# A change to a kernel

A Trainium2 kernel in raw Bass. Each change is traced through the code before it is run; then its result is given, and at the end why.

## The inputs

From the reference program:

~~~python
kernel_name = 'mk_decoder_preln_d2_seqx_r4_6f22cf'
~~~

The reference program's inputs, by name, type and shape:

~~~text
x: float32 [2, 512, 512]
ctx_2048: float32 [2, 1024, 512]
L0_attn_W_in: float32 [2048, 512]
L0_attn_conv_w: float32 [1024, 1024]
L0_attn_W_x: float32 [160, 1024]
L0_attn_W_dt: float32 [1024, 128]
L0_attn_b_dt: float32 [1024]
L0_attn_D: float32 [1024]
L0_attn_W_out: float32 [512, 1024]
L0_xattn_wq: float32 [512, 512]
L0_xattn_bq: float32 [512]
L0_xattn_wkv: float32 [1024, 512]
L0_xattn_bkv: float32 [1024]
L0_xattn_wp: float32 [512, 512]
L0_xattn_bp: float32 [512]
L0_ffn_sw1: float32 [256, 512]
L0_ffn_swg: float32 [256, 512]
L0_ffn_sw2: float32 [512, 256]
L0_ffn_rw1: float32 [16, 256, 128]
L0_ffn_rwg: float32 [16, 256, 128]
L0_ffn_rw2: float32 [16, 128, 256]
L0_ffn_Wg: float32 [16, 512]
L0_ffn_Wdown: float32 [128, 512]
L0_ffn_Wup: float32 [512, 128]
L0_ffn_biases: float32 [16]
L1_attn_qkv_w: float32 [6144, 512]
L1_attn_out_w: float32 [512, 2048]
L1_attn_gate_w: float32 [2048, 512]
L1_attn_norm_w: float32 [2048]
L1_xattn_Wq: float32 [512, 512]
L1_xattn_Wg: float32 [512, 512]
L1_xattn_bg: float32 [512]
L1_xattn_Wkv: float32 [1024, 512]
L1_xattn_Wo: float32 [512, 512]
L1_ffn_gate_w: float32 [2048, 512]
L1_ffn_up_w: float32 [2048, 512]
L1_ffn_down_w: float32 [512, 2048]
~~~

## The kernel

This version passes the check below. Parts that the changes do not touch are left out, as marked.

~~~python
import numpy as np
import concourse.bass as bass
from concourse import mybir
F32 = mybir.dt.float32
BF16 = mybir.dt.bfloat16
U32 = mybir.dt.uint32
F32R = mybir.dt.float32r
ALU = mybir.AluOpType
ACT = mybir.ActivationFunctionType
AX = mybir.AxisListType
P = 128
TOK, DM = 1024, 512
TT, KD = TOK // P, DM // P
BANK = 512
CTX = 2048
# ... lines 16 to 71 left out
def layernorm_dve(c, tag, aggr_done, rstd_done, normed):
# ... lines 73 to 82 left out
    for t in range(TT):
        nc.vector.tensor_scalar(c.xn[:, t, :], c.x[:, t, :], c.mv[:, t, 0:1], c.rstd[:, t:t + 1],
                                ALU.subtract, ALU.mult).then_inc(normed, 1)
class TileNorm:
# ... lines 87 to 102 left out
    def scale_dve(self, dve, t):
        c, nc = self.c, self.c.nc
        dve.wait_ge(self.rstd_done, t + 1)
        nc.vector.tensor_scalar(c.xn[:, t, :], c.x[:, t, :], c.mv[:, t, 0:1], c.rstd[:, t:t + 1],
                                ALU.subtract, ALU.mult).then_inc(self.normed, 1)
# ... lines 108 to 141 left out
def turn_and_split(c, tag, high, low, norm=None):
    nc = c.nc
    turned, high_done, low_done = c.sem(f"{tag}_turned"), c.sem(f"{tag}_high_done"), c.sem(f"{tag}_low_done")
    def tile_of(part, t):
        return part[:, :, t * P:(t + 1) * P]
    with nc.Block() as block:
# ... lines 148 to 152 left out
        def _(dve):
            if norm:
                layernorm_dve(c, tag, *norm)
            for t in range(TT):
                dve.wait_ge(high_done, t + 1)
                nc.vector.tensor_tensor(tile_of(low, t), c.ps[:, t, :].rearrange("p (k t) -> p k t", k=KD),
                                        tile_of(high, t).bitcast(F32), ALU.subtract).then_inc(low_done, 1)
# ... lines 160 to 201 left out
def mixer(c):
# ... lines 203 to 206 left out
    def parts(name, shape, high_at, low_at):
# ... lines 208 to 210 left out
    winx_parts = parts("winx", [P, KI, DM], 100, 116)
    conv_parts = parts("conv", [P, 2, KI, BANK], 132, 164)
    wp_parts = parts("wp", [P, KD, INTER], 52, 68)
    winzT = c.at("a_winzT", [P, KD, INTER], F32, 84)
    winz_parts = parts("winz", [P, KD, INTER], 100, 116)
    woutT = c.at("a_woutT", [P, KI, DM], F32, 132)
    wout_parts = parts("wout", [P, KI, DM], 148, 164)
    g_parts = parts("g", [P, KI, BANK], 84, 132)
    sz = c.at("a_sz", [P, 2, BANK], F32, 180)
    g = c.at("a_g", [P, 2, BANK], F32, 184)
    x_parts = parts("x", [P, KD, TOK], 16, 188)
# ... lines 222 to 236 left out
    with nc.Block() as block:
# ... lines 238 to 276 left out
        def _(dve):
            for i, (_, src, dst) in enumerate(SPLITS):
                dve.wait_ge(high, i + 1)
                nc.vector.tensor_tensor(dst[1], src, dst[0].bitcast(F32), ALU.subtract).then_inc(low, 1)
# ... lines 281 to 283 left out
            for j in range(2 * KD):
                n, m = j // KD, j % KD
                dve.wait_ge(fused_high, j + 1)
                nc.vector.tensor_tensor(wp_parts[1][:, m, n * BANK:(n + 1) * BANK], c.ps[:, j, :],
                                        wp_parts[0][:, m, n * BANK:(n + 1) * BANK].bitcast(F32), ALU.subtract).then_inc(fused_low, 1)
# ... lines 289 to 293 left out
    JOBS = [(n, m) for n in range(HALVES) for m in range(KI)]
# ... lines 295 to 304 left out
    with nc.Block() as block:
# ... lines 306 to 385 left out
        def _(dve):
            for half in range(2):
                col = slice(half * BANK, (half + 1) * BANK)
                dve.wait_ge(wz_high, half + 1)
                nc.vector.tensor_tensor(winz_parts[1][:, :, col], winzT[:, :, col], winz_parts[0][:, :, col].bitcast(F32),
                                        ALU.subtract).then_inc(wz_low, 1)
            dve.wait_ge(wo_high, 1)
            nc.vector.tensor_tensor(wout_parts[1][:], woutT[:], wout_parts[0][:].bitcast(F32), ALU.subtract).then_inc(wo_low, 1)
            dve.wait_ge(wo_low, 1)
            dve.wait_ge(in_d, 16)
            for j, (n, m) in enumerate(JOBS):
# ... lines 397 to 403 left out
                nc.vector.tensor_tensor(g_parts[1][:, m, :], g[:, j % 2, :], g_parts[0][:, m, :].bitcast(F32),
                                        ALU.subtract).then_inc(g_low, 1)
# ... lines 406 to 426 left out
                def low_start(i):
                    dve.wait_ge(b_high, i + 1)
                    _, src, dst = B_SPLITS[i]
                    nc.vector.tensor_tensor(dst[1], src, dst[0].bitcast(F32), ALU.subtract).then_inc(b_low, 1)
# ... lines 431 to 445 left out
def int8_rows(c, tag, src, ints, scale, n, start=None):
# ... lines 447 to 461 left out
class TokenNorm:
# ... lines 463 to 482 left out
    def scale_dve(self, dve, t, group):
        c = self.c
        dve.wait_ge(self.rstd_done, group)
        c.nc.vector.tensor_scalar(c.xn[:, t, :], c.x[:, t, :], c.mv[:, t, 0:1], c.rstd[:, t:t + 1],
                                  ALU.subtract, ALU.mult).then_inc(self.normed, 1)
# ... lines 488 to 501 left out
def cross_attention(c):
    nc, start = c.nc, c.start
    H, DH, KEYS = 16, 32, 1024
    KT = KEYS // P
    KF = c.at("b_KF", [P, KD, CTX], F32, 52)
    V = c.at("b_V", [P, CTX // P, H, DH], F32, 84)
    wk_parts, wv_parts, bv, bq, bk, sx = start.wk_parts, start.wv_parts, start.bv, start.bq, start.bk, start.sx
    wq = c.at("b_wq", [P, KD, DM], F32, 100)
    wp = c.at("b_wp", [P, KD, DM], F32, 108)
    wqT = c.at("b_wqT", [P, KD, DM], BF16, 132)
    wq_int = c.at("b_wq_int", [P, KD, DM], BF16, 136)
    wp_int = c.at("b_wp_int", [P, KD, DM], BF16, 140)
    sx_row = c.at("b_sx_row", [P, TOK], F32, 144)
    xq = c.at("b_xq", [P, TT, DM], BF16, 148)
    xqF = c.at("b_xqF", [P, KD, TOK], BF16, 156)
    q_raw = c.at("b_q_raw", [P, 2, BANK], F32, 164)
    ctxT = c.at("b_ctxT", [P, 2, KD, CHUNK], F32, 168)
    ctx_parts = [c.at("b_ctx_high", [P, 2, KD, CHUNK], F32R, 32), c.at("b_ctx_low", [P, 2, KD, CHUNK], F32R, 40)]
    qF = c.at("b_qF", [P, KD, TOK], F32, 16)
    o = c.at("b_o", [P, TT, DM], F32, 32)
    bp = c.at("b_bp", [P, DM], F32, 46)
    kS = [c.at(f"b_kS{i}", [P, 4, KEYS], F32R, kb) for i, kb in enumerate((132, 116))]
    qS = [c.at(f"b_qS{i}", [P, 4, BANK], F32R, kb) for i, kb in enumerate((148, 168))]
    k_parts = c.at("b_k_parts", [P, 2, KEYS], F32R, 156)
    q_parts = c.at("b_q_parts", [P, 2, BANK], F32R, 164)
    wpT = c.at("b_wpT", [P, KD, DM], BF16, 176)
    pr = c.at("b_pr", [P, 8, BANK], F32, 180)
    swp_row = c.at("b_swp_row", [P, DM], F32, 196)
    oT = c.at("b_oT", [P, BANK], F32, 198)
    VS = c.at("b_VS", [P, 4, KT * (DH + 1) + DH], F32, 200)
    nm_parts = c.at("b_nm_parts", [16, 2, 2, P], F32R, 204.75)
    nm = c.at("b_nm", [P, 2, 16], F32, 206.75)
    oinv = c.at("b_oinv", [P, 2, 4, 2], F32, 206.875)
    mark = c.at("b_mark", [1, 1], F32, 206.9375)
    last_max = c.at("b_last_max", [P, TT // 2], F32, 207)
    so_inv = c.at("b_so_inv", [P, TT], F32, 207.0625)
    oq = c.at("b_oq", [P, TT, DM], BF16, 84)
    oqF = c.at("b_oqF", [P, KD, TOK], BF16, 92)
    tmp = [c.at("b_tmp", [P, 2, DM], F32, 76), c.at("b_tmp_late", [P, 2, DM], F32, 128)]
    swq = c.at("b_swq", [P, KD], F32, 50.25)
    swp = c.at("b_swp", [P, KD], F32, 50.3125)
    so = c.at("b_so", [P, TT], F32, 50.375)
    NC = CTX // CHUNK
    PER = CHUNK // P
    in_wq, in_wp, in_bp = c.sem("b_in_wq"), c.sem("b_in_wp"), c.sem("b_in_bp")
    in_ctx = [c.sem(f"b_in_ctx{slot}") for slot in range(2)]
    ctx_high, ctx_low = c.sem("b_ctx_high"), c.sem("b_ctx_low")
    k_done, k_moved, v_done, v_moved = (c.sem(f"b_{n}") for n in ("k_done", "k_moved", "v_done", "v_moved"))
    x_max, x_scaled, x_rounded, x_int = (c.sem(f"b_{n}") for n in ("x_max", "x_scaled", "x_rounded", "x_int"))
    wq_ready, wp_ready = c.sem("b_wq_ready"), c.sem("b_wp_ready")
    turned, turned_act, turned_dve = c.sem("b_turned"), c.sem("b_turned_act"), c.sem("b_turned_dve")
    spread, spread_moved = c.sem("b_spread"), c.sem("b_spread_moved")
    scales_ready = c.sem("b_scales_ready")
    q_done, q_scaled, q_ready = c.sem("b_q_done"), c.sem("b_q_scaled"), c.sem("b_q_ready")
    first_norm = TokenNorm(c, "b_ln")
    SOURCES = ([(xq, xqF, t) for t in range(TT)] + [(wq_int, wqT, m) for m in range(KD)]
               + [(wp_int, wpT, m) for m in range(KD)])
    X_TURNS = TT + KD
    def turn_target(j):
        _, dst, m = SOURCES[j]
        return dst[:, :, m * P:(m + 1) * P]
    def turned_bank(j):
        return c.ps[:, j % 4, 0:BANK // 2].bitcast(BF16).rearrange("p (k t) -> p k t", k=KD)
    def context_parts(n):
        return [x[:, n % 2] for x in (start.ctx_parts if n < 2 else ctx_parts)]
    GROUPS = [(b, f) for b in range(2) for f in range(KD)]
    NG, QT = len(GROUPS), BANK // P
    UNITS = 4 * QT
    PAIRS = 2 * NG
    TILES, NT = 4 * KT, 4 * KT * NG
    TURNS_PER = 2 * KT // 4
    NSS = PAIRS * TURNS_PER
    RING, BANKS = 8, 3
    VW, VPAD = DH + 1, 2 * DH
    in_st = [[c.sem(f"b_in_st{i}{h}") for h in range(4)] for i in range(2)]
    in_rows = [c.sem(f"b_in_rows{i}") for i in range(2)]
    split_done, split_low, v_ready = c.sem("b_split_done"), c.sem("b_split_low"), c.sem("b_v_ready")
    job_done, job_read = c.sem("b_job_done"), c.sem("b_job_read")
    nm_split, ones_set, vones_set = (c.sem(f"b_{n}") for n in ("nm_split", "ones_set", "vones_set"))
    st_done, exp_done, av_done = (c.sem(f"b_{n}") for n in ("st_done", "exp_done", "av_done"))
    o_moved, inv_done = c.sem("b_o_moved"), c.sem("b_inv_done")
    SLOTS = 2 * TURNS_PER * 2
# ... lines 584 to 596 stand in the diff
        if g == 4 and 11 <= slot % SLOTS < 15:
            JOBS.append(("oturn", slot % SLOTS - 11, 0))
        if slot in range(4 * SLOTS + 14, 4 * SLOTS + 22, 2):
            JOBS.append(("oproj", (slot - 4 * SLOTS - 14) // 2, 0))
        if g == 6 and 5 <= slot % SLOTS < 9:
            JOBS.append(("xturn", slot % SLOTS - 5, 0))
        JOBS_AT.append(range(here, len(JOBS)))
    LAST_PAIR = len(JOBS) - 1
    STEPS_AT = {4 * SLOTS + at: step for at, step in
                [(4 + t, ("maxima", t)) for t in range(4)] + [(8, ("scales", 0))] + [(9 + t, ("rounded", t)) for t in range(4)]
                + [(15 + 2 * t, ("residual", t)) for t in range(4)] + [(23 + t, ("stats", t)) for t in range(4)]
                + [(27, ("variance", 0))] + [(34 + t, ("normed", t)) for t in range(4)]
                + [(60 + t, ("most", 4 + t)) for t in range(4)]
                + [(24 + 2 * t - 4 * SLOTS, ("bias", t)) for t in range(TT)]}
    head = c.head = ExpertsHead(c)
    biased = c.sem("b_biased")
    o_max, o_scaled, o_rounded = c.sem("b_o_max"), c.sem("b_o_scaled"), c.sem("b_o_rounded")
    added, stats_done, aggr_done, var_done, rstd_done, normed = (
        c.sem(f"c_ln_{n}") for n in ("added", "stats_done", "aggr_done", "var_done", "rstd_done", "normed"))
    oturned, oturned_moved, out_done, out_scaled, xturned, x_moved = (
        c.sem(f"b_{n}") for n in ("oturned", "oturned_moved", "out_done", "out_scaled", "xturned", "x_moved"))
    def token_rows(t):
        return slice(t * P, (t + 1) * P)
    def as_bf16(bank):
        return c.ps[:, bank, 0:BANK // 2].bitcast(BF16).rearrange("p (k t) -> p k t", k=KD)
    def tile_of(n):
        ss, i = n // 4, n % 4
        return ss // TURNS_PER, 2 * (ss % TURNS_PER) + i // 2, i % 2
    def split_rows(sp, g, h):
        s_, rows = g % 2, slice(h * DH, (h + 1) * DH)
        for place, part in enumerate((0, 0, 1)):
            sp.dma_start(kS[s_][place * DH:(place + 1) * DH, h, :].bitcast(F32),
                         k_parts[rows, part, :].bitcast(F32)).then_inc(in_st[s_][h], 16)
        for place, part in enumerate((0, 1, 0)):
            sp.dma_start(qS[s_][place * DH:(place + 1) * DH, h, :].bitcast(F32),
                         q_parts[rows, part, :].bitcast(F32)).then_inc(in_st[s_][h], 16)
    def maxima_rows(sp, g):
        s_ = g % 2
        sp.wait_ge(nm_split, 2 * (g + 1))
        for part in range(2):
            for h in range(4):
                sp.dma_start(qS[s_][96 + part:97 + part, h, :].bitcast(F32),
                             nm_parts[h * QT:(h + 1) * QT, s_, part, :].bitcast(F32)).then_inc(in_rows[s_], 16)
    def maximum_pe(pe, j):
        _, g, u = JOBS[j]
        h, t, s_, banks = u // QT, u % QT, g % 2, 2 * (j % 2)
        if t == 0:
            pe.wait_ge(in_st[s_][h], 96 * (g // 2 + 1))
        for n in range(2):
            last = nc.tensor.matmul(c.ps[:, banks + n, :], qS[s_][0:96, h, t * P:(t + 1) * P],
                                    kS[s_][0:96, h, n * BANK:(n + 1) * BANK], start=True, stop=True)
        return last
    def turn_maxima_pe(pe, j):
        _, g, _ = JOBS[j]
        pe.wait_ge(job_read, JOBS.index(("max", g, UNITS - 1)) + 1)
        return nc.tensor.transpose(c.ps[0:16, 2 * (j % 2), 0:P], nm[:, g % 2, :], c.ident[:])
    def maximum_dve(j):
        _, g, u = JOBS[j]
        banks = 2 * (j % 2)
        nc.vector.tensor_reduce(nm[:, g % 2, u:u + 1], c.ps[:, banks:banks + 2, :], AX.XY, ALU.max,
                                negate=True).then_inc(job_read, 1)
    def turn_maxima_dve(dve, j):
        _, g, _ = JOBS[j]
        moved = c.ps[0:16, 2 * (j % 2), 0:P]
        if g >= 2:
            dve.wait_ge(in_rows[g % 2], 128 * (g // 2))
        nc.vector.tensor_copy(nm_parts[:, g % 2, 0, :], moved).then_inc(nm_split, 1)
        dve.wait_ge(nm_split, 2 * g + 1)
        nc.vector.tensor_tensor(nm_parts[:, g % 2, 1, :], moved, nm_parts[:, g % 2, 0, :].bitcast(F32),
# ... lines 666 to 671 stand in the diff
        @block.sync
        def _(sp):
            ctx = tiled(c.dram["ctxT"])
            def context(n):
                if n >= 4:
                    sp.wait_ge(ctx_low, n - 3)
                sp.dma_start(ctxT[:, n % 2], ctx[:, :, n * CHUNK:(n + 1) * CHUNK]).then_inc(in_ctx[n % 2], 16)
            context(2)
            sp.dma_start(wq[:], tiled(c.dram["b_wq"])).then_inc(in_wq, 16)
            context(3)
# ... lines 682 to 695 stand in the diff
        def _(pe):
            def keys(n, m):
                j = n * KD + m
                if n >= 2:
                    pe.wait_ge(ctx_low, n - 1)
                if j >= 2:
                    pe.wait_ge(k_moved, j - 1)
                for k in range(KD):
                    last = product_of_parts(nc, c.ps[:, 4 + j % 2, 0:CHUNK], [w[:, k, m * P:(m + 1) * P] for w in wk_parts],
                                            [x[:, k, :] for x in context_parts(n)], k == 0, k == KD - 1)
                last.then_inc(k_done, 1)
            def values(n, i):
                j = n * PER + i
                if j >= 2:
                    pe.wait_ge(v_moved, j - 1)
                for k in range(KD):
                    last = product_of_parts(nc, c.ps[:, 6 + j % 2, :], [x[:, k, i * P:(i + 1) * P] for x in context_parts(n)],
                                            [w[:, k, :] for w in wv_parts], k == 0, k == KD - 1)
                last.then_inc(v_done, 1)
            def turn(j):
                src, _, m = SOURCES[j]
                if j < TT:
                    pe.wait_ge(x_int, j + 1)
                else:
                    pe.wait_ge(wq_ready if j < X_TURNS else wp_ready, 1)
                if j >= 4 and j % 2 == 0:
                    pe.wait_ge(turned_act, (j - 4) // 2 + 1)
                elif j >= 4:
                    pe.wait_ge(turned_dve, (j - 4) // 2 + 1)
                for k in range(KD):
                    last = nc.tensor.transpose(turned_bank(j)[:, k, :], src[:, m, k * P:(k + 1) * P], c.identb[:])
                last.then_inc(turned, 1)
            def first_job(j):
                if j >= 2:
                    pe.wait_ge(job_read, j - 1)
                last = maximum_pe(pe, j) if JOBS[j][0] == "max" else turn_maxima_pe(pe, j)
                last.then_inc(job_done, 1)
            for n in range(4):
                for m in range(KD):
                    keys(n, m)
                for i in range(PER):
                    values(n, i)
                if n == 1:
                    for j in range(X_TURNS):
                        turn(j)
                    pe.wait_ge(turned_act, X_TURNS // 2)
                    pe.wait_ge(turned_dve, X_TURNS // 2)
                    for t in range(TT):
                        last = nc.tensor.matmul(c.ps[:, t // 4, t % 4 * P:(t % 4 + 1) * P],
                                                sx[:, t:t + 1].to_broadcast([P, P]), c.ident[:], start=True, stop=True)
                    last.then_inc(spread, 1)
                if n == 2:
                    pe.wait_ge(spread_moved, 1)
                    for j in range(QJOBS):
                        n_, m = j // KD, j % KD
                        if j >= 4:
                            pe.wait_ge(q_scaled, j - 3)
                        for k in range(KD):
                            last = nc.tensor.matmul(c.ps[:, j % 4, :], wqT[:, k, m * P:(m + 1) * P],
                                                    xqF[:, k, n_ * BANK:(n_ + 1) * BANK], start=k == 0, stop=k == KD - 1)
                        last.then_inc(q_done, 1)
                    pe.wait_ge(q_scaled, QJOBS)
                    for j in range(X_TURNS, len(SOURCES)):
                        turn(j)
            pe.wait_ge(turned_act, len(SOURCES) // 2)
            pe.wait_ge(turned_dve, len(SOURCES) // 2)
            for n in range(4, NC):
                units = [(keys, m) for m in range(KD)] + [(values, i) for i in range(PER)]
                jobs = list(FIRST_AT[n])
                for at, (product, i) in enumerate(units):
                    product(n, i)
                    if len(units) - at <= len(jobs) or (n == 7 and jobs and at != 2):
                        first_job(jobs.pop(0))
        @block.scalar
        def _(act):
            def high_context(n):
                act.wait_ge(in_ctx[n % 2], 16 * (n // 2))
                if n < 4:
                    act.wait_ge(x_int, TT)
                else:
                    act.wait_ge(v_done, (n - 1) * PER)
                nc.scalar.activation(ctx_parts[0][:, n % 2], ctxT[:, n % 2], ACT.Copy).then_inc(ctx_high, 1)
            def move_keys(n):
                for m in range(KD):
                    j = n * KD + m
                    act.wait_ge(k_done, j + 1)
                    nc.scalar.activation(KF[:, m, n * CHUNK:(n + 1) * CHUNK], c.ps[:, 4 + j % 2, 0:CHUNK], ACT.Identity,
                                         bias=bk[:, m:m + 1]).then_inc(k_moved, 1)
            def move_turned(first, last):
                for j in range(first, last, 2):
                    act.wait_ge(turned, j + 1)
                    nc.scalar.activation(turn_target(j), turned_bank(j), ACT.Copy).then_inc(turned_act, 1)
            move_keys(0)
            high_context(2)
            move_keys(1)
            high_context(3)
            move_turned(0, X_TURNS)
            act.wait_ge(spread, 1)
            nc.scalar.activation(sx_row[:].rearrange("p (a n) -> p a n", a=2), c.ps[:, 0:2, :], ACT.Copy).then_inc(spread_moved, 1)
            move_keys(2)
            high_context(4)
            act.wait_ge(scales_ready, 2)
            for j in range(QJOBS):
                n, m = j // KD, j % KD
                act.wait_ge(q_scaled, j + 1)
                nc.scalar.activation(qF[:, m, n * BANK:(n + 1) * BANK], q_raw[:, j % 2, :], ACT.Identity,
                                     bias=bq[:, m:m + 1]).then_inc(q_ready, 1)
            move_turned(X_TURNS, len(SOURCES))
            move_keys(3)
            act.wait_ge(k_moved, 4 * KD)
            act.wait_ge(q_ready, QJOBS)
# ... lines 807 to 818 stand in the diff
                dve.wait_ge(ctx_high, n - 1)
                nc.vector.tensor_tensor(ctx_parts[1][:, n % 2], ctxT[:, n % 2], ctx_parts[0][:, n % 2].bitcast(F32),
                                        ALU.subtract).then_inc(ctx_low, 1)
            def move_value(n, i):
                j = n * PER + i
                dve.wait_ge(v_done, j + 1)
                nc.vector.tensor_tensor(V[:, j, :, :], c.ps[:, 6 + j % 2, :].rearrange("p (h d) -> p h d", h=H),
                                        bv[:].rearrange("p (h d) -> p h d", h=H), ALU.add).then_inc(v_moved, 1)
            def move_values(n):
                for i in range(PER):
                    move_value(n, i)
            def move_turned(first, last):
                for j in range(first + 1, last, 2):
                    dve.wait_ge(turned, j + 1)
                    nc.vector.tensor_copy(turn_target(j), turned_bank(j)).then_inc(turned_dve, 1)
            def first_job(j):
                dve.wait_ge(job_done, j + 1)
                if JOBS[j][0] == "max":
                    maximum_dve(j)
                else:
                    turn_maxima_dve(dve, j)
            first_norm.measure_dve(dve, TT - 1)
            first_norm.variance_dve(dve, slice(TT - 1, TT))
            for t in range(4, TT):
                if t == TT - 1:
                    first_norm.scale_dve(dve, t, 1)
                    dve.wait_ge(first_norm.normed, 1)
                nc.vector.tensor_reduce(sx[:, t:t + 1], c.xn[:, t, :], AX.X, ALU.max, apply_absolute_value=True).then_inc(x_max, 1)
            dve.wait_ge(x_max, 4)
            nc.vector.tensor_scalar(sx[:, 4:TT], sx[:, 4:TT], 1.0 / 127.0, 1e-8, ALU.mult, ALU.max).then_inc(x_scaled, 1)
            dve.wait_ge(x_scaled, 1)
            nc.vector.reciprocal(start.sx_inv[:, 4:TT], sx[:, 4:TT]).then_inc(x_scaled, 1)
            dve.wait_ge(x_scaled, 2)
            for t in range(4, TT):
                nc.vector.tensor_scalar(c.xn[:, t, :], c.xn[:, t, :], start.sx_inv[:, t:t + 1], ROUND, ALU.mult,
                                        ALU.add).then_inc(x_rounded, 1)
            for t in range(TT):
                if t >= 4:
                    dve.wait_ge(x_rounded, t - 3)
                nc.vector.tensor_scalar(xq[:, t, :], c.xn[:, t, :], -ROUND, None, ALU.add).then_inc(x_int, 1)
            move_values(0)
            low_context(2)
            dve.wait_ge(in_wq, 16)
            int8_rows(c, "b_wq8", wq, wq_int, swq, KD).then_inc(wq_ready, 1)
            move_values(1)
            low_context(3)
            nc.vector.tensor_scalar(swq[:], swq[:], DH ** -0.5, None, ALU.mult).then_inc(scales_ready, 1)
            nc.vector.tensor_scalar(bq[:], bq[:], DH ** -0.5, None, ALU.mult).then_inc(scales_ready, 1)
            move_turned(0, X_TURNS)
            dve.wait_ge(in_wp, 16)
            int8_rows(c, "b_wp8", wp, wp_int, swp, KD).then_inc(wp_ready, 1)
            move_values(2)
            low_context(4)
            dve.wait_ge(scales_ready, 2)
            dve.wait_ge(spread_moved, 1)
            for j in range(QJOBS):
                n, m = j // KD, j % KD
                dve.wait_ge(q_done, j + 1)
                if j >= 2:
                    dve.wait_ge(q_ready, j - 1)
                nc.vector.scalar_tensor_tensor(q_raw[:, j % 2, :], c.ps[:, j % 4, :], swq[:, m:m + 1],
                                               sx_row[:, n * BANK:(n + 1) * BANK], ALU.mult, ALU.mult).then_inc(q_scaled, 1)
            move_turned(X_TURNS, len(SOURCES))
            dve.wait_ge(split_done, 1)
            nc.vector.tensor_tensor(k_parts[:, 1, :], KF[:, 0, 0:KEYS], k_parts[:, 0, :].bitcast(F32), ALU.subtract).then_inc(split_low, 1)
            dve.wait_ge(split_done, 2)
            nc.vector.tensor_tensor(q_parts[:, 1, :], qF[:, 0, 0:BANK], q_parts[:, 0, :].bitcast(F32), ALU.subtract).then_inc(split_low, 1)
            move_values(3)
            low_context(5)
            nc.vector.memset(VS[:], 1.0).then_inc(vones_set, 1)
            dve.wait_ge(q_ready, QJOBS)
            nc.vector.memset(kS[0][96:98, :, :].bitcast(F32), 1.0).then_inc(ones_set, 1)
            for n in range(4, NC):
                jobs = list(FIRST_AT[n])
                units = [(None, m) for m in range(KD)] + [(move_value, i) for i in range(PER)]
                for at, (move, i) in enumerate(units):
                    if move:
                        move(n, i)
                    if len(units) - at <= len(jobs) or (n == 7 and jobs and at != 2):
                        first_job(jobs.pop(0))
                if n + 2 < NC:
                    low_context(n + 2)
# ... lines 901 to 918 stand in the diff
                    pool.wait_ge(vones_set, 1)
                if q >= 2:
                    pool.wait_ge(av_done, KT * (q - 1))
                for hh in range(2):
# ... lines 923 to 935 stand in the diff
                if g + 1 < NG:
                    values(2 * g + 2)
            for t in range(4, TT):
                pool.wait_ge(var_done, t - 2)
                nc.gpsimd.tensor_tensor(c.rstd[:, t:t + 1], c.var_eps[:, t:t + 1], c.neg_half[:, t:t + 1],
                                        ALU.pow).then_inc(rstd_done, 1)
        @block.sync
        def _(sp):
            def stack(g, h):
                sp.wait_ge(split_done, 2 + 4 * g)
                if g >= 2:
                    sp.wait_ge(st_done, TILES * (g - 2) + 2 * KT * (h // 2 + 1))
                split_rows(sp, g, h)
            sp.dma_start(bp[:], c.dram["b_bp"].partition_broadcast(P)).then_inc(in_bp, 16)
            for g in range(NG):
                for h in range(2):
                    if g + 1 < NG:
                        stack(g + 1, h)
                if g >= 1:
                    maxima_rows(sp, g)
                for h in range(2, 4):
                    if g + 1 < NG:
                        stack(g + 1, h)
                if g == 5:
                    head.load_shared(sp)
            sp.wait_ge(st_done, NT)
            head.load_up(sp, 0)
            sp.wait_ge(av_done, KT * PAIRS)
            head.load_up(sp, 1)
            head.load_down(sp)
            sp.wait_ge(head.in_r2, 16)
        @block.tensor
        def _(pe):
            def turn_output(t, bank):
                pe.wait_ge(o_rounded, 2 * (t + 1))
                for k in range(KD):
                    last = nc.tensor.transpose(as_bf16(bank)[:, k, :], oq[:, t, k * P:(k + 1) * P], c.identb[:])
                return last
            def project_output(t, bank):
                for k in range(KD):
                    last = nc.tensor.matmul(c.ps[:, bank, :], oqF[:, k, token_rows(t)], wpT[:, k, :],
                                            start=k == 0, stop=k == KD - 1)
                return last
            def turn_x(t, bank):
                pe.wait_ge(normed, t + 1)
                for k in range(KD):
                    last = nc.tensor.transpose(c.ps[:, bank, k * P:(k + 1) * P], c.xn[:, t, k * P:(k + 1) * P], c.ident[:])
                return last
            def job(j):
                kind, g, u = JOBS[j]
                banks = 2 * (j % 2)
                if j >= 2:
                    pe.wait_ge(job_read, j - 1)
                if kind == "max":
                    last = maximum_pe(pe, j)
                elif kind == "turn":
                    last = turn_maxima_pe(pe, j)
                elif kind == "spread":
                    for m in range(KD):
                        last = nc.tensor.matmul(c.ps[:, banks, m * P:(m + 1) * P],
                                                swp[:, m:m + 1].to_broadcast([P, P]), c.ident[:], start=True, stop=True)
                elif kind == "oturn":
                    last = turn_output(g, banks)
                elif kind == "oproj":
                    pe.wait_ge(job_read, JOBS.index(("oturn", g, 0)) + 1)
                    last = project_output(g, banks)
                elif kind == "xturn":
                    last = turn_x(g, banks)
                else:
                    pe.wait_ge(o_moved, g + 1)
                    for t in range(QT):
                        last = nc.tensor.transpose(c.ps[:, banks, t * P:(t + 1) * P], oT[:, t * P:(t + 1) * P], c.ident[:])
                last.then_inc(job_done, 1)
            def scores(n):
                q, k, hh = tile_of(n)
                g, h = q // 2, 2 * (q % 2) + hh
                if n % TILES == 0:
                    pe.wait_ge(in_rows[g % 2], 128 * (g // 2 + 1))
                if g == 1 and n % TILES == 0:
                    pe.wait_ge(ones_set, 2)
# ... lines 1016 to 1124 left out
        def _(dve):
# ... lines 1126 to 1153 left out
            def scale_x(t):
                dve.wait_ge(rstd_done, max(1, t - 2))
                nc.vector.tensor_scalar(c.xn[:, t, :], c.x[:, t, :], c.mv[:, t, 0:1], c.rstd[:, t:t + 1],
                                        ALU.subtract, ALU.mult).then_inc(normed, 1)
# ... lines 1158 to 1182 left out
            def job(j):
# ... lines 1184 to 1199 left out
                else:
                    b, f = GROUPS[g // 2]
# ... lines 1202 to 1210 left out
            for slot, here in enumerate(JOBS_AT):
                for j in here:
                    job(j)
                if slot in STEPS_AT:
                    step(*STEPS_AT[slot])
# ... lines 1216 to 1239 left out
class ExpertsHead:
    E, LAT, HID, SCALE = 16, 128, 256, 2.5
    KH = HID // P
    def __init__(self, c):
# ... lines 1244 to 1275 left out
        self.splits = [(loaded, w[:, h * half:(h + 1) * half], [p_[:, h * half:(h + 1) * half] for p_ in parts])
                       for loaded, w, parts in ((self.in_r1, self.r1T, self.r1_parts), (self.in_rg, self.rgT, self.rg_parts))
# ... lines 1278 to 1290 left out
        dst, src, loaded = ((self.r1T, "c_r1T", self.in_r1), (self.rgT, "c_rgT", self.in_rg))[which]
# ... lines 1292 to 1331 left out
        loaded, src, dst = self.splits[i]
# ... lines 1333 to 1339 left out
    def low_latent(self, dve, n):
# ... lines 1341 to 1343 left out
        c.nc.vector.tensor_tensor(self.xl_parts[1][:, tok], c.ps[:, 7, :], self.xl_parts[0][:, tok].bitcast(F32),
                                  ALU.subtract).then_inc(self.lat_low, 1)
# ... lines 1346 to 1352 left out
    def low_weights(self, dve, i):
        _, src, dst = self.splits[i]
        dve.wait_ge(self.r_high, i + 1)
        self.c.nc.vector.tensor_tensor(dst[1], src, dst[0].bitcast(F32), ALU.subtract).then_inc(self.r_low, 1)
# ... lines 1357 to 1384 left out
def experts(c):
# ... lines 1386 to 1396 left out
    with nc.Block() as block:
        @block.tensor
        def _(pe):
            def up(e):
                for i in range(PER):
                    j = e * PER + i
                    _, n, m = UP[j]
                    for bank, parts, freed, done in ((j % 2, rg_parts, r_done, g_done), (2 + j % 2, r1_parts, h_done, a_done)):
                        if j >= 2:
                            pe.wait_ge(freed, j - 1)
                        product_of_parts(nc, c.ps[:, bank, :], [w_[:, e, m * P:(m + 1) * P] for w_ in parts],
# ... lines 1408 to 1471 left out
def linear_attention(c):
    nc = c.nc
    H, D = 32, 64
# ... lines 1475 to 1487 left out
    w3_parts = [take(f"w3_{part}", [P, 3, KD, P], F32R, 6) for part in ("high", "low")]
# ... lines 1489 to 1494 left out
    qF = take("qF", [P, TOK], F32, 4)
# ... lines 1496 to 1499 left out
    ga_parts = [take(f"ga_{part}", [P, SG, TOK], F32R, 8) for part in ("high", "low")]
# ... lines 1501 to 1510 left out
    c.context = ctx = Context(c)
# ... lines 1512 to 1569 left out
    def tile_of(part, t):
        return part[:, :, t * P:(t + 1) * P]
    def x_bank(t):
        return c.ps[:, 2 + t % 2, :].rearrange("p (k t) -> p k t", k=KD)
    with nc.Block() as block:
# ... lines 1575 to 1624 left out
        def _(pe):
# ... lines 1626 to 1655 left out
            def queries_keys(p, first, last):
                for i in range(first, last):
                    part, n = part_of(p, i)
                    pe.wait_ge(w_low[part], p + 1)
                    project(first_job(p) + i, part, n)
# ... lines 1661 to 1673 left out
            def products(p, b):
# ... lines 1675 to 1679 left out
                for ch in range(CH):
                    tok = slice((b * CH + ch) * P, (b * CH + ch + 1) * P)
                    for hh in range(2):
                        rows = slice(hh * D, (hh + 1) * D)
                        last = nc.tensor.matmul(c.ps[:, 2 + (j + hh) % 2, ch * P:(ch + 1) * P], kF[rows, tok], qF[rows, tok],
# ... lines 1685 to 1776 left out
        def _(act):
            def pair(p, first=0, last=6):
                j = first_job(p)
                for i in range(first, last):
                    act.wait_ge(proj_done, j + i + 1)
                    part, n = part_of(p, i) if i < 4 else (2, i - 4)
# ... lines 1783 to 1787 left out
                    if part == 1 and p >= 1:
# ... lines 1789 to 1791 left out
                    if i < 4:
                        dst = (qF, kF)[part][:, tok]
# ... lines 1794 to 1796 left out
                    if n == 1 and p + 1 < PAIRS:
                        high_weights(p + 1, part)
# ... lines 1799 to 1863 left out
            for i, (loaded, count, raw, parts) in enumerate(c_splits):
                act.wait_ge(loaded, count)
                if i == 2:
                    for slot in range(FSLOTS):
                        act.wait_ge(stored_f[slot], 16 * (FUNITS // FSLOTS))
                nc.scalar.activation(parts[0], raw, ACT.Copy).then_inc(c_high, 1)
        @block.gpsimd
        def _(pool):
# ... lines 1872 to 1875 left out
            for p in range(PAIRS):
# ... lines 1877 to 1879 left out
                for n in range(2):
                    pool.wait_ge(proj_moved, first_job(p) + (2 * n if p == 0 else n) + 1)
                    tok = slice(n * BANK, (n + 1) * BANK)
                    nc.gpsimd.tensor_tensor(qD[:, tok].rearrange("p (c i) -> p c i", i=P),
                                            qF[:, tok].rearrange("p (c i) -> p c i", i=P),
# ... lines 1885 to 1893 left out
        def _(dve):
# ... lines 1895 to 1921 left out
            def round_weights(parts):
                for _ in range(parts):
# ... lines 1924 to 1968 left out
            def low_gated(p, b):
                tok = slice(b * BANK, (b + 1) * BANK)
                dve.wait_ge(ga_high, 2 * p + b + 1)
                nc.vector.tensor_tensor(ga_parts[1][:, p % SG, tok], ga[:, p % 2, tok],
                                        ga_parts[0][:, p % SG, tok].bitcast(F32), ALU.subtract).then_inc(ga_low, 1)
            def low_outputs(i):
                dve.wait_ge(wo_high, i + 1)
                nc.vector.tensor_tensor(wo_parts[1][:], wo[:], wo_parts[0][:].bitcast(F32), ALU.subtract).then_inc(wo_low, 1)
            def context_low(i):
                loaded, count, raw, parts = c_splits[i]
                dve.wait_ge(c_high, i + 1)
                nc.vector.tensor_tensor(parts[1], raw, parts[0].bitcast(F32), ALU.subtract).then_inc(c_low, 1)
# ... lines 1981 to 1990 left out
            def low_weights(p, i):
                if p < PAIRS:
                    dve.wait_ge(w_high[i], p + 1)
                    nc.vector.tensor_tensor(w3_parts[1][:, i], w3[:, i], w3_parts[0][:, i].bitcast(F32),
                                            ALU.subtract).then_inc(w_low[i], 1)
            def low_values(g):
                dve.wait_ge(wv_high, g + 1)
                nc.vector.tensor_tensor(wv_parts[1][:], wv[:], wv_parts[0][:].bitcast(F32), ALU.subtract).then_inc(wv_low, 1)
            def low_x(t):
                dve.wait_ge(x_high, t + 1)
                nc.vector.tensor_tensor(tile_of(x_parts[1], t), x_bank(t), tile_of(x_parts[0], t).bitcast(F32),
                                        ALU.subtract).then_inc(x_low, 1)
# ... lines 2003 to 2055 left out
class GatedTensors:
    def __init__(self, c):
# ... lines 2058 to 2066 left out
        self.qF = c.at("e_qF", [P, KD, TOK], F32, 116)
# ... lines 2068 to 2075 left out
def gated_cross_attention(c):
# ... lines 2077 to 2080 left out
    ctx = c.context
# ... lines 2082 to 2085 left out
    in_ctx = [c.sem(f"e_in_ctx{slot}") for slot in range(2)]
# ... lines 2087 to 2092 left out
    with nc.Block() as block:
# ... lines 2094 to 2108 left out
        def _(pe):
# ... lines 2110 to 2112 left out
            for j in range(ST):
# ... lines 2114 to 2117 left out
                for bank, parts, freed, done in ((j % 4, ctx.wk_parts, k_ready, k_done), (4 + j % 4, ctx.wv_parts, v_ready, v_done)):
# ... lines 2119 to 2124 left out
                    for k in range(KD):
                        rows = [x[:, j // TILES % 2, k, j % TILES * P:(j % TILES + 1) * P] for x in ctx.ctx_parts]
                        last = product_of_parts(nc, c.ps[:, bank, :], rows, [w[:, k, :] for w in parts], k == 0, k == KD - 1)
# ... lines 2128 to 2153 left out
        def _(dve):
            def low_context(n):
                dve.wait_ge(ctx_high, n - 1)
                nc.vector.tensor_tensor(ctx.ctx_parts[1][:, n % 2], ctx.ctxT[:, n % 2], ctx.ctx_parts[0][:, n % 2].bitcast(F32),
                                        ALU.subtract).then_inc(ctx_low, 1)
            for _, _, raw, parts in c.context_rest:
                nc.vector.tensor_tensor(parts[1], raw, parts[0].bitcast(F32), ALU.subtract).then_inc(rest_low, 1)
# ... lines 2161 to 2195 left out
def mx_round(c, step, steps, rounded, src, aux, n):
# ... lines 2197 to 2207 left out
    for i in range(n):
        dve.wait_ge(step, first + 2 * n + i + 1)
        vector.tensor_tensor(srcs[i], srcs[i], auxs[i], ALU.subtract).then_inc(rounded, 1)
# ... lines 2211 to 2214 left out
def mx_feed_forward(c):
# ... lines 2216 to 2219 left out
    def parts(name, shape, kb, size):
        return [c.at(f"f_{name}_high", shape, F32R, kb), c.at(f"f_{name}_low", shape, F32R, kb + size)]
    gT = parts("gT", [P, 2, KD, BANK], 52, 16)
    uT = parts("uT", [P, 2, KD, BANK], 84, 16)
    dT = parts("dT", [P, 2, KD, DM], 116, 16)
# ... lines 2225 to 2231 left out
    hF = parts("hF", [P, 2, KD, P], 32, 4)
# ... lines 2233 to 2258 left out
    TURNS = [("w", j, r) for j in range(2) for r in range(KD)] + FIRST
    for s in range(STEPS + LAG):
        TURNS += x_turns(s) + h_turns(s) + (w_turns(s) if s < STEPS else [])
    TURN_AT = {e: i for i, e in enumerate(TURNS)}
# ... lines 2263 to 2280 left out
    JOBS = [(n, m) for n in range(2) for m in range(KD)]
# ... lines 2282 to 2303 left out
    def turn_bank(e):
        return c.ps[:, bank_at(TURN_AT[e]), :].rearrange("p (k o) -> p k o", k=KD)
    with nc.Block() as block:
        @block.sync
        def _(sp):
            sp.dma_start(e.woT[:], tiled(c.dram["e_woT"])).then_inc(in_wo, 16)
            sp.wait_ge(kv_done, 2)
            for j in range(len(FJOBS)):
                if j >= 2:
                    sp.wait_ge(turned, TURN_AT[("w", j - 2, KD - 1)] + 1)
# ... lines 2314 to 2331 left out
        def _(dve):
            steps = [0]
            def low(e):
                i, (high, low_) = TURN_AT[e], turn_parts(e)
                dve.wait_ge(high_done, i + 1)
                nc.vector.tensor_tensor(low_, turn_bank(e), high.bitcast(F32), ALU.subtract).then_inc(low_done, 1)
# ... lines 2338 to 2362 left out
            for i, (raw, parts_) in enumerate(SPLITS):
                dve.wait_ge(w_high, i + 1)
                nc.vector.tensor_tensor(parts_[1][:], raw[:], parts_[0][:].bitcast(F32), ALU.subtract).then_inc(w_low, 1)
# ... lines 2366 to 2373 left out
            for j, (n, m) in enumerate(JOBS):
                dve.wait_ge(q_exp, j + 1)
                nc.vector.scalar_tensor_tensor(e.qF[:, m, tokens(n)], c.ps[:, 4 + j % 2, :], 0.0, e.ex[:, j % 2, :],
# ... lines 2377 to 2407 left out
            for s in range(STEPS + LAG):
# ... lines 2409 to 2422 left out
                if s < STEPS:
                    dve.wait_ge(silu_done, s + 1)
                    dve.wait_ge(u_done, s + 1)
                    if s >= HR:
                        dve.wait_ge(turned, TURN_AT[("h", s - HR)] + 1)
# ... lines 2428 to 2440 left out
        def _(pe):
            def turn(e):
                i = TURN_AT[e]
# ... lines 2444 to 2462 left out
            def denominator(j):
# ... lines 2464 to 2467 left out
                nc.tensor.matmul(c.ps[:, j % 2, :], e.ksum[:, b, m, :], e.qF[:, m, tokens(b)],
                                 start=True, stop=True).then_inc(den_done, 1)
            def numerator(j):
# ... lines 2471 to 2473 left out
                nc.tensor.matmul(c.ps[:, 2 + j % 2, :], e.kv[:, b, m, :], e.qF[:, m, tokens(b)],
# ... lines 2475 to 2521 left out
            for s in range(STEPS + LAG):
# ... lines 2523 to 2526 left out
                if s < STEPS:
# ... lines 2528 to 2531 left out
                    pe.wait_ge(low_done, TURN_AT[("x", t)] + 1)
                    pe.wait_ge(low_done, TURN_AT[("w", 3 * n + 1, KD - 1)] + 1)
# ... lines 2534 to 2539 left out
                if s >= LAG:
                    d = s - LAG
                    pe.wait_ge(low_done, TURN_AT[("w", 3 * (d // TT) + 2, KD - 1)] + 1)
                    pe.wait_ge(low_done, TURN_AT[("h", d)] + 1)
# ... lines 2544 to 2552 left out
        def _(act):
            def high(e):
                act.wait_ge(turned, TURN_AT[e] + 1)
# ... lines 2556 to 2670 left out
~~~

## The check

Each version is built for the chip and then run in the instruction-level simulator with its race detector on. The run must end, and the outputs must be finite and agree with the reference within bounds. A version can fail by a data race, a semaphore race, a deadlock, NaN or inf, wrong values, a read of memory that it has not written, or a refusal by the build. The simulator fills memory that was never written with NaN and refuses most reads of bytes that still belong to an earlier tile. The race detector takes semaphore waits and drains, with what follows from them, as order. Queue order serves between TensorE's matmuls and transposes, except in the row-tile case below; on another engine it does not order a compute instruction's write after an earlier compute instruction's read, whatever the distance. It also counts as data races, when nothing orders them, two engines on one PSUM bank and 32-partition quadrant, reads included; two matmuls from different row tiles of one tiling mode into one bank and quadrant; and two Pool instructions in which different Q7 cores both read or both write the same 16 partitions, the cores being counted from each operand's start partition. A wait on an engine's compute instruction covers its earlier compute instructions. Most reads of SBUF or PSUM bytes last written under another tensor's name are refused, padding included.

## Change 1, to the kernel above

~~~diff
--- before.py
+++ after.py
@@ -584,13 +584,15 @@
     LEAD, TURN_AT = 6, 11
     JOBS, JOBS_AT = [("max", 0, u) for u in range(UNITS)] + [("turn", 0, 0)], []
     FIRST_JOBS = len(JOBS)
+    def first_slot(g, u):
+        return SLOTS * (g - 1) - LEAD + u if g > 1 else 3 + 10 * u // UNITS
     for slot in range(2 * NSS + 5):
         g, here = slot // SLOTS, len(JOBS)
-        JOBS += [("max", gg, u) for gg in range(1, NG) for u in range(UNITS) if max(0, SLOTS * (gg - 1) - LEAD + u) == slot]
+        JOBS += [("max", gg, u) for gg in range(1, NG) for u in range(UNITS) if first_slot(gg, u) == slot]
         q = (slot - 3) // (2 * TURNS_PER) - 1
         if slot == 2 * (TURNS_PER * (q + 1) + 1) + 1 and 0 <= q < PAIRS:
             JOBS.append(("pair", q, 0))
-        if g + 1 < NG and slot % SLOTS == TURN_AT:
+        if g + 1 < NG and slot % SLOTS == (TURN_AT if g else 13):
             JOBS.append(("turn", g + 1, 0))
         if slot == 20:
             JOBS.append(("spread", 0, 0))
@@ -666,6 +668,18 @@
                                 ALU.subtract).then_inc(nm_split, 1)
         dve.wait_ge(nm_split, 2 * (g + 1))
         nc.vector.memset(mark[:], 0.0).then_inc(job_read, 1)
+    def split_group(pool, g, part):
+        b, f = GROUPS[g]
+        k, q = KF[:, f, b * KEYS:(b + 1) * KEYS], qF[:, f, b * BANK:(b + 1) * BANK]
+        if part == 0:
+            for h in range(4):
+                pool.wait_ge(in_st[(g - 1) % 2][h], 96 * ((g - 1) // 2 + 1))
+        src, parts = ((k, k_parts), (q, q_parts))[part % 2]
+        if part < 2:
+            nc.gpsimd.tensor_copy(parts[:, 0, :], src).then_inc(split_done, 1)
+        else:
+            pool.wait_ge(split_done, 2 + 4 * (g - 1) + part - 1)
+            nc.gpsimd.tensor_tensor(parts[:, 1, :], src, parts[:, 0, :].bitcast(F32), ALU.subtract).then_inc(split_done, 1)
     QJOBS = 2 * KD
     FIRST_AT = {n: list(range(lo, hi)) for n, lo, hi in ((4, 0, 2), (5, 2, 8), (6, 8, 14), (7, 14, 17))}
     with nc.Block() as block:
@@ -682,14 +696,15 @@
             sp.dma_start(wp[:], tiled(c.dram["b_wp"])).then_inc(in_wp, 16)
             context(4)
             context(5)
+            context(6)
             sp.wait_ge(split_done, 2)
             sp.wait_ge(split_low, 2)
             sp.wait_ge(q_ready, QJOBS)
             sp.wait_ge(turned, len(SOURCES))
             for h in range(4):
                 split_rows(sp, 0, h)
-            context(6)
-            context(7)
+                if h == 1:
+                    context(7)
             maxima_rows(sp, 0)
             sp.wait_ge(in_rows[0], 128)
         @block.tensor
@@ -807,12 +822,14 @@
             nc.scalar.activation(k_parts[:, 0, :], KF[:, 0, 0:KEYS], ACT.Copy).then_inc(split_done, 1)
             nc.scalar.activation(q_parts[:, 0, :], qF[:, 0, 0:BANK], ACT.Copy).then_inc(split_done, 1)
             for n in range(4, NC):
+                move_keys(n)
                 if n + 1 < NC:
                     high_context(n + 1)
-                move_keys(n)
         @block.gpsimd
         def _(pool):
             first_norm.root_pool(pool, slice(TT - 1, TT))
+            for part in range(4):
+                split_group(pool, 1, part)
         @block.vector
         def _(dve):
             def low_context(n):
@@ -901,18 +918,6 @@
     with nc.Block() as block:
         @block.gpsimd
         def _(pool):
-            def split_group(g, part):
-                b, f = GROUPS[g]
-                k, q = KF[:, f, b * KEYS:(b + 1) * KEYS], qF[:, f, b * BANK:(b + 1) * BANK]
-                if part == 0:
-                    for h in range(4):
-                        pool.wait_ge(in_st[(g - 1) % 2][h], 96 * ((g - 1) // 2 + 1))
-                src, parts = ((k, k_parts), (q, q_parts))[part % 2]
-                if part < 2:
-                    nc.gpsimd.tensor_copy(parts[:, 0, :], src).then_inc(split_done, 1)
-                else:
-                    pool.wait_ge(split_done, 2 + 4 * (g - 1) + part - 1)
-                    nc.gpsimd.tensor_tensor(parts[:, 1, :], src, parts[:, 0, :].bitcast(F32), ALU.subtract).then_inc(split_done, 1)
             def values(q):
                 b, f = GROUPS[q // 2]
                 if q == 0:
@@ -923,13 +928,11 @@
                     nc.gpsimd.tensor_copy(VS[:, 2 * (q % 2) + hh, 0:KT * VW].rearrange("p (k d) -> p k d", k=KT)[:, :, 0:DH],
                                           V[:, b * KT:(b + 1) * KT, 4 * f + 2 * (q % 2) + hh, :]).then_inc(v_ready, 1)
             values(0)
-            for part in range(4):
-                split_group(1, part)
             for g in range(NG):
                 values(2 * g + 1)
                 if g + 2 < NG:
                     for part in range(4):
-                        split_group(g + 2, part)
+                        split_group(pool, g + 2, part)
                 if g == 6:
                     pool.wait_ge(var_done, 1)
                     nc.gpsimd.tensor_tensor(c.rstd[:, 0:4], c.var_eps[:, 0:4], c.neg_half[:, 0:4], ALU.pow).then_inc(rstd_done, 1)
~~~

### Trace

1. The hunks, in order.
 - `first_slot`: group 1 maxima move from slots 0–9 to `3 + 10 * u // UNITS`; later groups keep their formula. The group 1 turn moves from slot 11 to 13. This touches the order of `JOBS`, banks `2 * (j % 2)` and `job_read`.
 - `split_group` becomes a function of `cross_attention` with a `pool` argument. It touches `k_parts`, `q_parts`, `split_done` and `in_st`.
 - Sync queue: `context(6)` moves before the split waits, and `context(7)` goes between `split_rows(sp, 0, 1)` and `split_rows(sp, 0, 2)`. This touches `ctxT` and `in_ctx`.
 - ACT: `move_keys(n)` now precedes `high_context(n + 1)` for n from 4. This touches `k_done`, `k_moved` and `ctx_high`.
 - Pool, first block: gains `split_group(pool, 1, 0..3)`.
 - Pool, second block: loses its local `split_group` and the group 1 calls.

2. Constants. KD = 4, QT = 4, UNITS = 16, NG = 8, TURNS_PER = 4, SLOTS = 16. The line defining CHUNK is left out. `FIRST_AT` names n = 4 to 7 and `context(7)` is the last, so NC = 8, CHUNK = 256 and PER = 2. `ctxT` then takes 8 KiB from 168, which meets `b_wpT` at 176. Each n has 4 keys units and 2 values units, six in all.

3. Job slots. For u = 0, 1, 2, 5, 12, 15 `first_slot(1, u)` gives 3, 3, 4, 6, 10, 12. The turn at 13 follows u = 15 at slot 12, as `turn_maxima_pe` needs through `JOBS.index(("max", g, UNITS - 1)) + 1`. Group 2 maxima start at slot 10, so (max, 2, 0) to (max, 2, 3) now come before turn 1. Does that overwrite `nm`? They write `nm[:, 0, :]`, while turn 1 reads `nm[:, 1, :]`; turn 0 has long been read. The group 2 stacks wait for `st_done` 16 and 32, as before. The score loop that sets those counts against slots is left out, so nothing more is claimed here.

4. `split_group(pool, 1, ...)` in the first block. GROUPS[1] = (0, 1), so the sources are `KF[:, 1, 0:1024]` and `qF[:, 1, 0:512]`. Are they written? ACT waits `k_moved` 16 and `q_ready` QJOBS before its two `split_done` increments; sync waits `split_done` 2 before the DMAs; Pool waits `in_st[0][h]` 96, which is six DMAs of 16, for all four h. So the reads follow the writes. The same chain orders Pool's overwrite of `k_parts` and `q_parts` after the DMA reads, and sync's `split_low` 2 puts DVE's reads before it too. `split_done` goes 2 to 6, parts 2 and 3 wait for 3 and 4, and `stack(1, h)` waits for 6. The operands are SBUF tensors, so the Trainium skill's ban on Pool in PSUM is not touched. ACT writes only KF columns from 1024 at n = 4 and later. This closes.

5. `context(6)`. It waits `ctx_low` 3, that is `low_context(4)`, which itself waited `ctx_high` 3. So both readers of the old `ctxT[:, 0]` have finished. `low_context(4)` needs `context(4)`, issued earlier on sync, and `in_wp`, also earlier. No loop is formed.

6. `context(7)`. It waits `ctx_low` 4, that is `low_context(5)`, which needs `high_context(5)`. That now stands behind `move_keys(4)` on ACT. Could keys(4, m) be stuck? They wait `ctx_low` 3 and `k_moved` only. At n = 4 there are two first jobs; `len(units) - at <= len(jobs)` first holds at at = 4, so all four keys units precede job 0. `move_keys(4)` completes, `high_context(5)` follows once v_done is 8, and `low_context(5)` runs on DVE before its n loop. `split_rows` for h = 2 and 3 then go out.

7. The ACT swap at the next trip, n = 5. ACT runs `move_keys(5)`, then `high_context(6)`. Is anything needed for keys(5, 3) waiting on `high_context(6)`? `move_keys(5)` waits `k_done` 21, 22, 23, 24 for j = 20 to 23.
 - PE at n = 5: `FIRST_AT[5]` is jobs 2 to 7, six jobs for six units. At at = 0 the test is 6 <= 6, then 5 <= 5, then 4 <= 4. So the order is keys(5,0), job 2, keys(5,1), job 3, keys(5,2), job 4, keys(5,3), job 5.
 - Waits from `pe.wait_ge(job_read, j - 1)`: job 2 needs 1, job 3 needs 2, job 4 needs 3.
 - DVE at n = 4: move_value(4,0), job 0, move_value(4,1), job 1. `job_read` is then 2. Next comes `low_context(n + 2)`, that is `low_context(6)`, with `dve.wait_ge(ctx_high, n - 1)` = 5.
 - `ctx_high` counts contexts 2, 3, 4, 5 as 1 to 4; the fifth increment is `high_context(6)`.

8. Closing the circle. `job_read` 3 comes only from job 2 on DVE, in its n = 5 loop, behind `low_context(6)`. That waits for `high_context(6)` on ACT, which is behind `move_keys(5)`. `move_keys(5)` waits for `k_done` 24, which keys(5,3) gives. On PE keys(5,3) stands behind job 4, which waits for `job_read` 3. Each engine takes its waits in program order, so the four edges form a cycle.

9. Is there another way out of it? The first-block increments of `job_read` are those of `maximum_dve` and the memset of `turn_maxima_dve`, both called from DVE's `first_job`. The first-block increments of `ctx_high` are in `high_context` alone. Before the change `high_context(6)` stood ahead of `move_keys(5)` and needed only `in_ctx[0]` 48 and v_done 10, both reachable without job 4. The order of the two calls is therefore what closes the cycle, and no timing avoids it.

10. Remaining place: removal of the group 1 split from the second block. Its waits go with it, and `split_group(pool, g + 2, part)` still waits `in_st[1]` for g = 0. Nothing fails there, and the stop in the first block comes earlier.

11. Weighing. The new Pool accesses and the early context loads are ordered, and no race appears before the stop. The certain fault is the cycle PE job 4, DVE `low_context(6)`, ACT `move_keys(5)`, PE keys(5,3). The forecast is that the run stops in the first block of the cross attention, at n = 5.

Verdict before the run: it deadlocks (chance of passing: 2 in 100).

### Result

The version deadlocked.

~~~text
DeadlockException: Deadlock detected!
simulate(): machine quiescent with 18 timeline(s) still parked — deadlock:
  core 0 I-1608: parked on SemWait { wait: SyncWait { sync_type: semaphore, id: 147, ant_name: Some("b_nm_split"), wait_mode: sem_ge_imm, wait_value: Some(2), wait_reg: None }, receive_overhead_ns: 0 }
  core 0 I-2213: parked on SemWait { wait: SyncWait { sync_type: semaphore, id: 146, ant_name: Some("b_job_read"), wait_mode: sem_ge_imm, wait_value: Some(3), wait_reg: None }, receive_overhead_ns: 12 }
  core 0 I-2558: parked on SemWait { wait: SyncWait { sync_type: semaphore, id: 108, ant_name: Some("b_k_done"), wait_mode: sem_ge_imm, wait_value: Some(24), wait_reg: None }, receive_overhead_ns: 8 }
  core 0 I-2752: parked on SemWait { wait: SyncWait { sync_type: semaphore, id: 106, ant_name: Some("b_ctx_high"), wait_mode: sem_ge_imm, wait_value: Some(5), wait_reg: None }, receive_overhead_ns: 7 }
[cut]
~~~

## Trying a fix

Steps 7 and 8 found this cycle: I-2213 is PE job 4 on `b_job_read` 3, I-2558 ACT's `move_keys(5)` on `b_k_done` 24, I-2752 DVE's `low_context(6)` on `b_ctx_high` 5. The list is cut. `high_context(n + 1)` must come first; n = 6 repeats the slip.

~~~diff
--- before.py
+++ after.py
@@ -823,7 +823,7 @@
             nc.scalar.activation(q_parts[:, 0, :], qF[:, 0, 0:BANK], ACT.Copy).then_inc(split_done, 1)
             for n in range(4, NC):
-                move_keys(n)
                 if n + 1 < NC:
                     high_context(n + 1)
+                move_keys(n)
         @block.gpsimd
         def _(pool):
~~~

With the old call order, `high_context(6)` needs only `in_ctx[0]` 48 and `v_done` 10, and `high_context(7)` needs `in_ctx[1]` 48 and `v_done` 12; neither depends on a blocked key move. `context(7)` needs `ctx_low` 4, reached before DVE's n loop. No count or space changes. The remaining risk is the second block, hidden so far: group 1 maxima and its turn at slot 13 against left-out score lines. Chance of passing: 86 in 100.

The patched version passed the check.

The pass confirms that restoring the call order cures the deadlock, at n = 6 too, in the simulator; the patched version was not run on a chip. It adds no wait. It gives up one part of the change, the key moves ahead of the next `high_context`, and keeps the rest, no part of which was tested alone. Issuing `low_context(n + 1)` on DVE after trip n's jobs is another place to mend, untried.

## Why change 1 failed

The deciding rule comes from the code: each engine takes its waits in program order, so a call put in front holds back every increment behind it. Before the change `high_context(6)` stood ahead of `move_keys(5)`, and neither of its waits needs job 4. A chip would stop as well (not run): the semaphore waits form the cycle by themselves, and the Trainium skill's debugging page counts unsatisfiable semaphore waits among the causes of hangs.

The trace in hindsight. The forecast was right. Steps 7 and 8 decided it and hold. The parked `nm_split` 2 is a consequence that the trace did not name: `maxima_rows(sp, 0)` waits there for the turn job. Step 3 left group 2's stacks against the slots open, since the score loop is left out, and step 2 inferred CHUNK = 256 from the names printed. The first does not carry the verdict; the count of six units in step 7 rests on the second, and the parked waits agree with it. The pass of the patched version bears out, for the simulator, the moved Pool splits of step 4, the early context loads of steps 5 and 6 and the new job slots of step 3 taken together, since it keeps all of them.

To carry over. When two calls on one engine's queue are swapped inside a pipelined loop, follow the wait of the call now in front through the other engines' queues, interleaved jobs included, and check that no link needs an increment from the call now behind it.
